# A change to a kernel

A Trainium2 kernel in raw Bass. Each change is traced through the code before it is run; then its result is given, and at the end why.

## The inputs

From the reference program:

~~~python
kernel_name = 'mk_decoder_postln_d4_seqx_r8_c3b6ec'
~~~

The reference program's inputs, by name, type and shape:

~~~text
x: float32 [8, 128, 256]
ctx_1024: float32 [8, 128, 128]
fside_BxSx2_0: float32 [8, 128, 2]
mask_BxS2_bf1: bool [8, 128]
L0_attn_Win: float32 [12320, 256]
L0_attn_Wout: float32 [256, 2048]
L0_attn_A_log: float32 [32]
L0_attn_dt_bias: float32 [32]
L0_attn_conv_w_x: float32 [32, 64, 4]
L0_attn_conv_w_b: float32 [32, 128, 4]
L0_attn_conv_w_c: float32 [32, 128, 4]
L0_xattn_Wq: float32 [256, 256]
L0_xattn_Wkv: float32 [128, 512]
L0_xattn_Wout: float32 [256, 256]
L0_xattn_bout: float32 [256]
L0_ffn_Wr: float32 [256, 8]
L0_ffn_br: float32 [8]
L0_ffn_Wd: float32 [8, 256, 16]
L0_ffn_bd: float32 [8, 16]
L0_ffn_Wu: float32 [8, 16, 256]
L0_ffn_bu: float32 [8, 256]
L1_attn_W_x: float32 [96, 256]
L1_attn_W_dt: float32 [256, 64]
L1_attn_b_dt: float32 [256]
L1_attn_A_log: float32 [256, 16]
L1_attn_D: float32 [256]
L1_xattn_Wq: float32 [256, 256]
L1_xattn_bq: float32 [256]
L1_xattn_Wk: float32 [128, 256]
L1_xattn_bk: float32 [256]
L1_xattn_Wv: float32 [128, 256]
L1_xattn_bv: float32 [256]
L1_xattn_Wkv_dca: float32 [128, 512]
L1_xattn_bkv_dca: float32 [512]
L1_xattn_qn_w: float32 [16]
L1_xattn_qn_b: float32 [16]
L1_xattn_kn_w: float32 [16]
L1_xattn_kn_b: float32 [16]
L1_xattn_kn_dca_w: float32 [16]
L1_xattn_kn_dca_b: float32 [16]
L1_xattn_Wo: float32 [256, 256]
L1_xattn_bo: float32 [256]
L1_ffn_w1: float32 [704, 256]
L1_ffn_w2: float32 [256, 704]
L1_ffn_w3: float32 [704, 256]
L2_attn_Wq: float32 [256, 256]
L2_attn_bq: float32 [256]
L2_attn_Wk: float32 [256, 256]
L2_attn_bk: float32 [256]
L2_attn_Wv: float32 [256, 256]
L2_attn_bv: float32 [256]
L2_attn_Wo: float32 [256, 256]
L2_attn_bo: float32 [256]
L2_xattn_Wq: float32 [256, 2048]
L2_xattn_Wk: float32 [128, 1024]
L2_xattn_Wv: float32 [128, 1024]
L2_xattn_Wo: float32 [2048, 256]
L2_ffn_weight: float32 [256, 256]
L2_ffn_scale: float32 [256]
L2_ffn_expert_masks: float32 [32, 256, 256]
L2_ffn_router_w: float32 [32, 256]
L3_attn_Wq: float32 [256, 256]
L3_attn_Wk: float32 [256, 256]
L3_attn_Wv: float32 [256, 256]
L3_attn_Wo: float32 [256, 256]
L3_xattn_Wq: float32 [256, 256]
L3_xattn_Wkv: float32 [128, 512]
L3_xattn_Wout: float32 [256, 256]
L3_xattn_bout: float32 [256]
L3_ffn_w_gate: float32 [704, 256]
L3_ffn_w_up: float32 [704, 256]
L3_ffn_w_down: float32 [256, 704]
L3_ffn_up_reorder_index: int32 [256]
L3_ffn_down_reorder_index: int32 [704]
~~~

## The kernel

This version passes the check below. Parts that the changes do not touch are left out, as marked.

~~~python
from collections import namedtuple
from contextlib import ExitStack
import numpy as np
import concourse.bass as bass
from concourse import mybir
F32 = mybir.dt.float32
F32R = mybir.dt.float32r
BF16 = mybir.dt.bfloat16
F16 = mybir.dt.float16
I32 = mybir.dt.int32
U16 = mybir.dt.uint16
ALU = mybir.AluOpType
ACT = mybir.ActivationFunctionType
AX = mybir.AxisListType
P = 128
B = 8
D = 256
DC = D // P
T = B * P
# ... lines 20 to 22 left out
HID = 704
# ... lines 24 to 28 left out
        self.sem = ctx.enter_context(nc.semaphore(name))
        self.base = 0
        self.here = 0
    def up(self, trips=1):
        self.here += trips
        return self.sem
    def at(self, n):
        return n + (self.base + CREDIT + 1)
# ... lines 37 to 41 left out
        self.sem = ctx.enter_context(nc.semaphore(name))
        self.n = 0
        self.loop = None
    def then(self, eng, ins):
        self.n += 1
        ins.then_inc(self.sem, 1)
        eng.wait_ge(self.sem, self.n if self.loop is None else self.loop + self.n)
    def enter(self, i, per_trip):
        self.before, self.per_trip = self.n, per_trip
# ... lines 51 to 79 left out
def pack_self_attention(i, pre, bias):
    out = [("wq", rows(i[pre + "Wq"].T)), ("wk", rows(i[pre + "Wk"].T)), ("wv", rows(i[pre + "Wv"].T)),
           ("wo", rows(i[pre + "Wo"].T))]
    if bias:
# ... lines 84 to 88 left out
def pack(i, name):
# ... lines 90 to 119 left out
        E, _, R = i[pre + "Wd"].shape
# ... lines 121 to 123 left out
    if name == "L1_attn":
        wx = i[pre + "W_x"].T
        bc = wx[:, RANK:]
        return [("wx_dt", rows(wx[:, :RANK])), ("wx_bc", rows(np.concatenate([bc, bc, bc], axis=1))), ("w_dt", i[pre + "W_dt"].T),
                ("b_dt", column(i[pre + "b_dt"])), ("a_log", rows(i[pre + "A_log"])), ("d", column(i[pre + "D"]))]
# ... lines 129 to 131 left out
    if name == "L2_ffn":
        return [("router", rows(i[pre + "router_w"].T)), ("weight", rows(i[pre + "weight"].T)), ("scale", everywhere(i[pre + "scale"]))]
# ... lines 134 to 178 left out
    return (chosen * 0x3F80).astype(np.uint16).reshape(P, 4 * P)
CONST16 = {"ident": (0, P), "ones": (P, P), "after_row": (2 * P, 4 * P), "before_row": (6 * P, 4 * P)}
def layout(parts):
    at, out = 0, {}
    for name, a in parts:
        out[name] = (at, a.shape[1])
        at += a.shape[1]
    return out, at
def joined(parts):
    return np.ascontiguousarray(np.concatenate([a if a.shape[0] == P else padded(a) for _, a in parts], axis=1))
ARENA = (4608, 10240)
# ... lines 190 to 196 stand in the diff
    "state_ready", "read_ready", "added", "mask_loaded0", "mask_loaded1", "mask_loaded2", "mask_loaded3",
    "expert_ready", "product_ready", "product_taken", "weights0", "weights1", "split_ready", "raw_ready", "tap_ready",
    "conv_ready", "conv_silu", "x_turned", "dtx_ready", "z_psum", "z_ready", "pair_ready", "decay_psum",
    "decays_ready", "cb_psum", "mixed_ready", "y_part", "y_copied", "square_ready", "gated_ready", "squares_summed",
    "sums_ready", "sums_used", "wq_ready", "wT_psum", "wT_ready", "spread_ready",
    "masked_ready", "limits_ready", "limitsT_psum", "limitsT_ready", "exponents_ready", "values_spread",
    "read_psum", "read_copied", "read_turned",
)
class Program:
    def __init__(self, nc, dram, layouts, out, ctx):
        self.nc, self.dram, self.layouts, self.out = nc, dram, layouts, out
        sb = lambda name, shape, dt=F32: ctx.enter_context(nc.sbuf_tensor(name, shape, dt))
        self.psum = ctx.enter_context(nc.psum_tensor("psum", [P, 8 * 512], F32))
        self.bank = [self.psum[:, n * 512:(n + 1) * 512] for n in range(8)]
        self.X = sb("X", [P, B, D])
        self.XT = sb("XT", [P, DC, T])
# ... lines 213 to 223 left out
        self.pool_chain = Chain(nc, ctx, "pool_chain")
        self.sub = 0
    def c(self, name):
        at, n = self.layouts["const"][0][name]
        return self.const[:, at:at + n]
    def c16(self, name):
        at, n = CONST16[name]
        return self.const16[:, at:at + n]
    def w(self, name):
        at, n = self.layouts[SUBLAYERS[self.sub]][0][name]
        return self.arena[self.sub % 2][:, at:at + n]
# ... lines 235 to 251 left out
def load_inputs(p, x, const):
    nc, s = p.nc, p.s
    with nc.Block(no_gpsimd_drain=True) as block:
# ... lines 255 to 263 left out
        def _(dve):
            for n, v in enumerate((1e-5, 1e-6, np.pi / 2)):
# ... lines 266 to 269 left out
            for q in range(4):
                cols = slice(q * P, (q + 1) * P)
                p.dve_chain.then(dve, nc.vector.tensor_tensor(p.c16("after_row")[:, cols], p.c("up_to"), p.c("ident"), ALU.subtract))
                nc.vector.tensor_scalar(p.c16("after_row")[:, cols], p.c16("after_row")[:, cols], NEG, None, ALU.mult)
                nc.vector.tensor_scalar(p.c16("before_row")[:, cols], p.c("up_to"), -NEG, NEG, ALU.mult, ALU.add)
    p.close()
def transpose_x(p):
    nc, s = p.nc, p.s
    with nc.Block(no_gpsimd_drain=True) as block:
        @block.tensor
        def _(pe):
            for b in range(B):
# ... lines 282 to 284 left out
                if b % 2:
                    ins.then_inc(s.xT_psum.up(), 1)
        @block.scalar
        def _(act):
            for j in range(B // 2):
                act.wait_ge(s.xT_psum.sem, s.xT_psum.at(j))
                xT_out(nc.scalar.copy, p, j, p.bank[j])
    p.close()
def xT_out(copy, p, j, bank):
    dst = p.XT[:, :, 2 * j * P:(2 * j + 2) * P].rearrange("p c (b t) -> p b c t", b=2)
    return copy(dst, bank[:, :].rearrange("p (b c t) -> p b c t", b=2, c=DC))
def epilogue(p, O=None, y=None, bias=None, last=False):
    nc, s, bank = p.nc, p.s, p.bank
    with ExitStack() as ctx, nc.Block(no_gpsimd_drain=True) as block:
# ... lines 299 to 307 left out
        def _(sync):
            if p.weights_total is not None:
                sync.wait_ge(s.weights_loaded.sem, p.weights_total)
            if last:
                for j in range(J):
                    sync.wait_ge(s.x_ready.sem, s.x_ready.at(j))
                    sync.dma_start(p.out[:, 2 * j:2 * j + 2, :], p.X[:, 2 * j:2 * j + 2, :]).then_inc(s.stored.up(16), 16)
                sync.wait_ge(s.stored.sem, s.stored.at(s.stored.here - 1))
        @block.tensor
        def _(pe):
            for j in range(J + 1):
                if O is not None and j < J:
# ... lines 320 to 324 left out
                    ins.then_inc(s.oT_psum.up(), 1)
                if j and (O is not None or y is not None):
                    if O is not None:
                        pe.wait_ge(s.oT_ready.sem, s.oT_ready.at(j - 1))
# ... lines 329 to 337 left out
            if not last:
                for j in range(J):
                    pe.wait_ge(s.x_ready.sem, s.x_ready.at(j))
# ... lines 341 to 345 left out
                    ins.then_inc(s.xT_psum.up(), 1)
        @block.scalar
        def _(act):
            if O is not None:
                for j in range(J):
                    act.wait_ge(s.oT_psum.sem, s.oT_psum.at(j))
                    nc.scalar.copy(OT[:, 2 * j:2 * j + 2, :, :].rearrange("p b c t -> p (b c t)"), bank[4 + j][:, :]
                                   ).then_inc(s.oT_ready.up(), 1)
            for j in range(J + 2):
                if j < J:
                    act.wait_ge(s.moments_ready.sem, s.moments_ready.at(j))
                    nc.scalar.activation(deviation[:, 2 * j:2 * j + 2], moments[:, 2 * j:2 * j + 2, 1], ACT.Sqrt, bias=p.tiny[:, 0:1]
                                         ).then_inc(s.deviation_ready.up(), 1)
                if j >= 2 and not last:
                    act.wait_ge(s.xT_psum.sem, s.xT_psum.at(j - 2))
                    xT_out(nc.scalar.copy, p, j - 2, bank[4 + j - 2])
        @block.vector
        def _(dve):
            then = lambda ins: p.dve_chain.then(dve, ins)
            src = p.X if added is None else added
            for j in range(J + 1):
                if j < J:
                    two = slice(2 * j, 2 * j + 2)
                    if added is not None:
                        if bias is not None:
                            dve.wait_ge(s.bias_added.sem, s.bias_added.at(j))
# ... lines 372 to 378 left out
                    ins.then_inc(s.moments_ready.up(), 1)
                if j:
                    two = slice(2 * j - 2, 2 * j)
                    dve.wait_ge(s.deviation_ready.sem, s.deviation_ready.at(j - 1))
# ... lines 383 to 386 left out
                    ins.then_inc(s.x_ready.up(), 1)
        @block.gpsimd
        def _(pool):
            if bias is not None:
                both = bias.rearrange("p (o n) -> p o n", o=1).broadcast_to([P, 2, D])
                for j in range(J):
                    nc.gpsimd.tensor_tensor(p.X[:, 2 * j:2 * j + 2, :], p.X[:, 2 * j:2 * j + 2, :], both, ALU.add
                                            ).then_inc(s.bias_added.up(), 1)
# ... lines 395 to 413 left out
def project(p, QT, KT, V, rope, cross, scale, biased, heads):
# ... lines 415 to 424 left out
    with ExitStack() as ctx, nc.Block(no_gpsimd_drain=True) as block:
# ... lines 426 to 438 left out
        def _(pe):
            for n, (name, k, _) in enumerate(kinds):
# ... lines 441 to 453 left out
                ins.then_inc(s.tile_ready.up(), 1)
        @block.scalar
        def _(act):
            for n, name, k in tiles.of("act"):
                act.wait_ge(s.tile_ready.sem, s.tile_ready.at(n))
# ... lines 459 to 465 left out
        def _(dve):
            for n, name, k in tiles.of("dve"):
                dve.wait_ge(s.tile_ready.sem, s.tile_ready.at(n))
# ... lines 469 to 490 left out
def attend(p, QT, KT, V, O, heads, causal=False, parts=((0, P),), beside=None):
# ... lines 492 to 502 left out
    with ExitStack() as ctx, nc.Block(no_gpsimd_drain=True) as block:
# ... lines 504 to 542 left out
        def _(pe):
# ... lines 544 to 578 left out
            def limit(u):
                pe.wait_ge(s.limitsT_ready.sem, s.limitsT_ready.at(u))
                for slot in range(4):
                    cols = slice(slot * P, (slot + 1) * P)
# ... lines 583 to 635 left out
        def _(act):
# ... lines 637 to 643 left out
            for u in range(U + 2):
# ... lines 645 to 649 left out
                if u < U:
# ... lines 651 to 653 left out
                    for k in range(2):
                        nc.scalar.activation(PT[:, u % 2, 2 * k:2 * k + 2, :, :].rearrange("p r h q -> p (r h q)"),
                                             p.psum[:, (2 + 2 * k) * 512:(4 + 2 * k) * 512], ACT.Exp).then_inc(s.probs_ready.up(), 1)
# ... lines 657 to 704 left out
def rope_tables(p, pos, ctxT):
    nc, s, bank = p.nc, p.s, p.bank
    with ExitStack() as ctx, nc.Block(no_gpsimd_drain=True) as block:
# ... lines 708 to 717 left out
        def _(pe):
# ... lines 719 to 722 left out
            ins.then_inc(s.tile_ready.up(), 1)
        @block.vector
        def _(dve):
            then = lambda ins: p.dve_chain.then(dve, ins)
            dve.wait_ge(s.tile_ready.sem, s.tile_ready.at(0))
            for half in range(2):
                cols = slice(half * 512, (half + 1) * 512)
# ... lines 730 to 735 left out
            ins.then_inc(s.x_ready.up(), 1)
        @block.scalar
        def _(act):
            act.wait_ge(s.x_ready.sem, s.x_ready.at(0))
# ... lines 740 to 751 left out
def two_part_attention(p):
# ... lines 753 to 755 left out
    with ExitStack() as ctx:
# ... lines 757 to 760 left out
        with ExitStack() as inner:
            sb2 = lambda name, shape, dt=F32: inner.enter_context(nc.sbuf_tensor(name, shape, dt))
            raw = [sb2("raw_q", [P, B, D]), sb2("raw_k", [P, B, D])]
# ... lines 764 to 771 left out
            with nc.Block(no_gpsimd_drain=True) as block:
# ... lines 773 to 787 left out
                def _(pe):
                    wq = p.wc("wq", DC)
                    for n, (kind, k) in enumerate(tiles):
# ... lines 791 to 806 left out
                        ins.then_inc(s.tile_ready.up(), 1)
                @block.vector
                def _(dve):
                    for n, (kind, k) in enumerate(tiles):
                        dve.wait_ge(s.tile_ready.sem, s.tile_ready.at(n))
# ... lines 812 to 815 left out
                        else:
                            bias = p.w("b" + kind).rearrange("p (o n) -> p o n", o=1).broadcast_to([P, 2, D])
# ... lines 818 to 824 left out
            with nc.Block(no_gpsimd_drain=True) as block:
                @block.vector
                def _(dve):
# ... lines 828 to 832 left out
                    for k in range(2):
                        then(nc.vector.tensor_reduce(mean[:, k, :], grouped(raw[k]), AX.X, ALU.add))
                        then(nc.vector.tensor_scalar(mean[:, k, :], mean[:, k, :], 1.0 / hd, None, ALU.mult))
                        nc.vector.tensor_tensor(grouped(raw[k]), grouped(raw[k]), wide(mean, k), ALU.subtract).then_inc(s.centred.up(), 1)
# ... lines 837 to 839 left out
                    for k in range(2):
                        dve.wait_ge(s.squared.sem, s.squared.at(k))
                        then(nc.vector.tensor_reduce(var[:, k, :], grouped(square[k]), AX.X, ALU.add))
                        nc.vector.tensor_scalar(var[:, k, :], var[:, k, :], 1.0 / hd, 1e-6, ALU.mult, ALU.add
                                                ).then_inc(s.moments_ready.up(), 1)
                    for k in range(2):
                        dve.wait_ge(s.deviation_ready.sem, s.deviation_ready.at(k))
                        then(nc.vector.reciprocal(var[:, k, :], var[:, k, :]))
                        dve.wait_ge(s.centred.sem, s.centred.at(k))
                        nc.vector.tensor_tensor(grouped(raw[k]), grouped(raw[k]), wide(var, k), ALU.mult).then_inc(s.x_ready.up(), 1)
                    for j in range(B // 2):
                        dve.wait_ge(s.xT_psum.sem, s.xT_psum.at(B // 2 + j))
# ... lines 852 to 857 left out
                def _(act):
# ... lines 859 to 862 left out
                    for k in range(2):
                        act.wait_ge(s.centred.sem, s.centred.at(k))
                        nc.scalar.activation(square[k][:, :, :], raw[k][:, :, :], ACT.Square).then_inc(s.squared.up(), 1)
                    for k in range(2):
                        act.wait_ge(s.moments_ready.sem, s.moments_ready.at(k))
                        nc.scalar.activation(var[:, k, :], var[:, k, :], ACT.Sqrt).then_inc(s.deviation_ready.up(), 1)
                    for j in range(B // 2):
                        act.wait_ge(s.xT_psum.sem, s.xT_psum.at(j))
# ... lines 871 to 874 left out
                def _(pe):
                    pe.wait_ge(s.sums_ready.sem, s.sums_ready.at(0))
                    nc.tensor.matmul(bank[0][:, 0:3], p.c("ones"), ternary.sums[:, :], start=True, stop=True).then_inc(s.spread_ready.up(), 1)
                    for n in range(8):
                        k, j = divmod(n, B // 2)
                        pe.wait_ge(s.x_ready.sem, s.x_ready.at(k))
# ... lines 881 to 884 left out
                        ins.then_inc(s.xT_psum.up(), 1)
# ... lines 886 to 888 left out
def grouped_attention(p):
# ... lines 890 to 893 left out
    with ExitStack() as ctx:
# ... lines 895 to 921 left out
        scale = float(P ** -0.5)
        with nc.Block(no_gpsimd_drain=True) as block:
# ... lines 924 to 936 left out
            def _(pe):
                for h in range(H):
# ... lines 939 to 941 left out
                    if h % 2:
                        ins.then_inc(s.tile_ready.up(), 1)
                pe.wait_ge(s.masked_ready.sem, s.masked_ready.at(0))
                pe.wait_ge(s.operands_ready.sem, s.operands_ready.at(0))
                for h in range(H):
# ... lines 947 to 951 left out
                    if h % 2:
                        ins.then_inc(s.tile_ready.up(), 1)
            @block.scalar
            def _(act):
                nc.scalar.copy(XT_hi[:, :, :], p.XT[:, :, :]).then_inc(s.x_ready.up(), 1)
                for j in range(H // 2):
                    act.wait_ge(s.tile_ready.sem, s.tile_ready.at(j))
                    nc.scalar.activation(M[:, 0, 2 * j:2 * j + 2, :, :].rearrange("p h c n -> p (h c n)"), bank[j][:, :], ACT.Copy, scale=scale
                                         ).then_inc(s.tile_out_act.up(), 1)
                for j in range(0, H // 2, 2):
                    act.wait_ge(s.tile_ready.sem, s.tile_ready.at(H // 2 + j))
                    nc.scalar.copy(onward[:, 2 * j:2 * j + 2, :].rearrange("p h n -> p (h n)"), bank[j][:, :])
            @block.vector
            def _(dve):
                dve.wait_ge(s.x_ready.sem, s.x_ready.at(0))
# ... lines 967 to 972 left out
                for j in range(1, H // 2, 2):
                    dve.wait_ge(s.tile_ready.sem, s.tile_ready.at(H // 2 + j))
                    nc.vector.tensor_copy(onward[:, 2 * j:2 * j + 2, :].rearrange("p h n -> p (h n)"), bank[j][:, :])
        p.close()
        with nc.Block(no_gpsimd_drain=True) as block:
            @block.sync
            def _(sync):
                p.load_next(sync)
                for n, (at, cols, _, _, _) in enumerate(fp8.jobs):
                    if n >= 2:
                        sync.wait_ge(s.wq_ready.sem, s.wq_ready.at(n - 2))
                    sync.dma_start(stage[:, n % 2, :cols], p.dram["L3_ffn"][:, at:at + cols]).then_inc(staged[n % 2].up(16), 16)
            @block.tensor
            def _(pe):
                x_part = lambda k, c, cols: (XT_hi[:, c, cols], XT_lo[:, c, cols])[k]
                ALL = [(km, kx, c) for km, kx in ((0, 0), (0, 1), (1, 0)) for c in range(DC)]
                def queries(j, t):
# ... lines 990 to 992 left out
                    cols = slice(2 * j * P, (2 * j + 2) * P)
# ... lines 994 to 997 left out
                    ins.then_inc(s.tile_ready.up(), 1)
# ... lines 999 to 1016 left out
                def read(n):
                    pe.wait_ge(s.probsT_ready.sem, s.probsT_ready.at(n))
                    if n >= 2:
                        pe.wait_ge(s.oT_ready.sem, s.oT_ready.at(n - 2))
                    nc.tensor.matmul(psumO[n % 2][:, :], values[:, n // G, :], probsT[:, n % 2, :], start=True, stop=True
                                     ).then_inc(s.pv_done.up(), 1)
                def onwards(n):
                    b, g = divmod(n, G)
                    pe.wait_ge(s.oT_ready.sem, s.oT_ready.at(n))
# ... lines 1026 to 1044 left out
            def _(act):
                nc.scalar.preload_act_table(ACT.Exp)
                for n in range(N + 3):
                    if n < N:
# ... lines 1049 to 1051 left out
                        for h in range(4):
                            ins = nc.scalar.activation(probs[:, n % 2, h, :], scores[n % 2][:, h * P:(h + 1) * P], ACT.Exp,
                                                       bias=negmax[:, n % 2, h:h + 1], accum_out=sums[:, n % 2, h:h + 1])
                        ins.then_inc(s.probs_ready.up(), 1)
                    if n >= 3:
# ... lines 1057 to 1059 left out
                        nc.scalar.copy(OT[:, (n - 3) % 2, :, :].rearrange("p h t -> p (h t)"), psumO[(n - 3) % 2][:, :]).then_inc(s.oT_ready.up(), 1)
            @block.vector
            def _(dve):
                then = lambda ins: p.dve_chain.then(dve, ins)
                then(nc.vector.memset(fp8.top[:, :], 1.0))
                def largest(n):
                    _, cols, K, _, _ = fp8.jobs[n]
# ... lines 1067 to 1072 left out
                def rounded(n):
                    _, cols, K, _, _ = fp8.jobs[n]
                    round_fp8(p, dve, fp8.of(n), stage[:K, n % 2, :cols], big[:K, :cols]).then_inc(s.wq_ready.up(), 1)
                def queries_out(j, t):
                    dve.wait_ge(s.tile_ready.sem, s.tile_ready.at(8 * j + t))
# ... lines 1078 to 1109 left out
class QuantisedWeights:
    def __init__(self, p, ctx):
        sb = lambda name, shape, dt=F32: ctx.enter_context(p.nc.sbuf_tensor(name, shape, dt))
        where = p.layouts["L3_ffn"][0]
        self.jobs, self.at, total = [], [], 0
        for which, name in enumerate(("gate", "up", "down")):
            for c in range(DC if name == "down" else HC):
                cols = HID if name == "down" else D
# ... lines 1118 to 1128 left out
    then = lambda ins: p.dve_chain.then(dve, ins)
# ... lines 1130 to 1137 left out
    then = lambda ins: p.dve_chain.then(dve, ins)
# ... lines 1139 to 1163 left out
        self.sums, self.scale, self.inv = sb("abs_sums", [P, 3]), sb("weight_scale", [P, 3]), sb("weight_inv", [P, 3])
# ... lines 1165 to 1173 left out
        then = lambda ins: self.p.dve_chain.then(dve, ins)
# ... lines 1175 to 1239 left out
def gated_ffn(p, fp8):
    nc, s, bank = p.nc, p.s, p.bank
    with ExitStack() as ctx:
# ... lines 1243 to 1253 left out
        up = sb("up", [P, 2, HID])
# ... lines 1255 to 1278 left out
        with nc.Block(no_gpsimd_drain=True) as block:
# ... lines 1280 to 1321 left out
            def _(act):
                nc.scalar.preload_act_table(ACT.Silu)
                with act.Fori(0, B // 2) as i:
                    for r in range(2):
# ... lines 1326 to 1331 left out
                        nc.scalar.activation(silu[:, r, :], gate[:, r, :] if fp8 else psum_gate, ACT.Silu,
                                             scale=xback[:, 0, bass.ds(n, 1)]).then_inc(s.silu_ready.up(4), 1)
# ... lines 1334 to 1389 left out
def state_space(p):
# ... lines 1391 to 1393 left out
    with ExitStack() as ctx:
        sb = lambda name, shape, dt=F32: ctx.enter_context(nc.sbuf_tensor("ssm_" + name, shape, dt))
        gated = sb("gated", [P, PAIRS, T])
        at = p.layouts[SUBLAYERS[p.sub + 1]][1]
# ... lines 1398 to 1405 left out
        with ExitStack() as inner:
            sb2 = lambda name, shape, dt=F32: inner.enter_context(nc.sbuf_tensor("ssm_" + name, shape, dt))
# ... lines 1408 to 1410 left out
            raw = spare(2, DC, 3 * P)
# ... lines 1412 to 1415 left out
            dtx = spare(2, B, P)
# ... lines 1417 to 1431 left out
            with ExitStack() as first, nc.Block(no_gpsimd_drain=True) as block:
# ... lines 1433 to 1457 left out
                def _(pe):
                    def project_z(g, b):
# ... lines 1460 to 1462 left out
                        if n == 0:
                            pe.wait_ge(s.x_ready.sem, s.x_ready.at(1))
# ... lines 1465 to 1476 left out
                    ins.then_inc(s.tile_ready.up(), 1)
# ... lines 1478 to 1483 left out
                    ins.then_inc(s.tile_ready.up(), 1)
# ... lines 1485 to 1487 left out
                def _(act):
                    nc.scalar.copy(XT_hi[:, :, :], p.XT[:, :, :]).then_inc(s.x_ready.up(), 1)
                    nc.scalar.activation(a[:, :], p.w("a_log"), ACT.Exp).then_inc(s.exp_ready.up(), 1)
# ... lines 1491 to 1493 left out
                    nc.scalar.activation(u[:, :, :], u[:, :, :], ACT.Exp).then_inc(s.exp_ready.up(), 1)
# ... lines 1495 to 1500 left out
                def _(dve):
                    then = lambda ins: p.dve_chain.then(dve, ins)
                    dve.wait_ge(s.x_ready.sem, s.x_ready.at(0))
                    nc.vector.tensor_tensor(XT_lo[:, :, :], p.XT[:, :, :], XT_hi[:, :, :].bitcast(F32), ALU.subtract).then_inc(s.x_ready.up(), 1)
                    dve.wait_ge(s.tile_ready.sem, s.tile_ready.at(0))
# ... lines 1506 to 1509 left out
                    dve.wait_ge(s.exp_ready.sem, s.exp_ready.at(1))
# ... lines 1511 to 1518 left out
                    dve.wait_ge(s.tile_ready.sem, s.tile_ready.at(1))
# ... lines 1520 to 1542 left out
            with nc.Block(no_gpsimd_drain=True) as block:
                @block.sync
                def _(sync):
                    def load(m, r, has_a, has_b, has_next, trips):
                        for half in range(2) if has_a else ():
# ... lines 1548 to 1553 left out
                            sync.dma_start(raw[:, half, :, :n], src).then_inc(weights_here[half].up(16 * trips), 16)
# ... lines 1555 to 1676 left out
                def _(act):
                    def step(m, r, has_a, has_b, has_next, trips):
# ... lines 1679 to 1689 left out
                        def decay(pair_m, g):
                            act.wait_ge(s.decay_psum.sem, s.decay_psum.at(pair_m * 4 + g))
                            act.wait_ge(s.y_part.sem, s.y_part.at(pair_m * 4 + (g - 4)))
                            nc.scalar.activation(decays[:, g, :], decay_bank(g)[:, :], ACT.Exp).then_inc(s.decays_ready.up(trips), 1)
# ... lines 1694 to 1713 left out
                        if has_b:
                            act.wait_ge(s.y_part.sem, s.y_part.at(m * 4 + -1))
                            act.wait_ge(s.gated_ready.sem, s.gated_ready.at(m + -2))
                            nc.scalar.copy(y_copy[:, :], p.psum[:, 4 * 512:6 * 512]).then_inc(s.y_copied.up(trips), 1)
                            act.wait_ge(s.squares_summed.sem, s.squares_summed.at(m + -2))
                            nc.scalar.activation(square[:, :], p.psum[:, 4 * 512:6 * 512], ACT.Square).then_inc(s.square_ready.up(trips), 1)
# ... lines 1720 to 1787 left out
        with nc.Block(no_gpsimd_drain=True) as block:
# ... lines 1789 to 1799 left out
            def _(dve):
                then = lambda ins: p.dve_chain.then(dve, ins)
                nc.vector.memset(zeros[:, :], 0.0).then_inc(s.added.up(), 1)
                nc.vector.tensor_scalar(squares[:, :, :], squares[:, :, :], 1.0 / 64, 1e-6, ALU.mult, ALU.add
                                        ).then_inc(s.moments_ready.up(), 1)
                dve.wait_ge(s.deviation_ready.sem, s.deviation_ready.at(0))
                then(nc.vector.reciprocal(squares[:, :, :], squares[:, :, :]))
                def scale(n):
                    if n >= 2:
                        dve.wait_ge(s.oT_psum.sem, s.oT_psum.at(n - 2))
# ... lines 1810 to 1815 left out
                for n in range(PAIRS):
                    dve.wait_ge(s.oT_ready.sem, s.oT_ready.at(n))
# ... lines 1818 to 1825 left out
            def _(pe):
# ... lines 1827 to 1830 left out
                def turn(n):
# ... lines 1832 to 1836 left out
                    ins.then_inc(s.oT_psum.up(), 1)
# ... lines 1838 to 1853 left out
            def _(act):
                act.wait_ge(s.moments_ready.sem, s.moments_ready.at(0))
                nc.scalar.activation(squares[:, :, :], squares[:, :, :], ACT.Sqrt).then_inc(s.deviation_ready.up(), 1)
                for n in range(PAIRS):
                    act.wait_ge(s.oT_psum.sem, s.oT_psum.at(n))
                    if n >= 2:
                        act.wait_ge(s.pv_done.sem, s.pv_done.at(n - 2))
                    nc.scalar.copy(scaledT[0][:, n % 2, :, :].rearrange("p b t -> p (b t)"), turned(n)).then_inc(s.oT_ready.up(), 1)
# ... lines 1862 to 1865 left out
def low_rank_experts(p):
    nc, s, bank = p.nc, p.s, p.bank
    E, R, K = 8, 16, 2
    BONUS = 3.0 * (1.0 - 1 / 625)
    with ExitStack() as ctx:
# ... lines 1871 to 1883 left out
        with nc.Block(no_gpsimd_drain=True) as block:
# ... lines 1885 to 1888 left out
            def _(pe):
                for b in range(B):
                    for c in range(DC):
                        ins = nc.tensor.matmul(bank[0][:, b * E:(b + 1) * E], p.XT[:, c, b * P:(b + 1) * P], wr[:, c, :],
                                               start=(c == 0), stop=(c == DC - 1))
                ins.then_inc(s.tile_ready.up(), 1)
                for b in range(B):
                    for c in range(DC):
                        ins = nc.tensor.matmul(bank[1 + b // 4][:, b % 4 * P:(b % 4 + 1) * P], p.XT[:, c, b * P:(b + 1) * P], wd[:, c, :],
                                               start=(c == 0), stop=(c == DC - 1))
                ins.then_inc(s.tile_ready.up(), 1)
# ... lines 1900 to 1908 left out
            def _(act):
                act.wait_ge(s.dt_ready.sem, s.dt_ready.at(0))
                nc.scalar.activation(gates[:, :, :], logits[:, :, :], ACT.Exp).then_inc(s.exp_ready.up(), 1)
                act.wait_ge(s.hT_psum.sem, s.hT_psum.at(0))
                nc.scalar.copy(gatesT[:, :], p.psum[:E, 3 * 512:5 * 512])
                act.wait_ge(s.hT_psum.sem, s.hT_psum.at(1))
                nc.scalar.copy(hT[:, :, :].rearrange("p b t -> p (b t)"), p.psum[:, 5 * 512:7 * 512])
            @block.vector
            def _(dve):
                then = lambda ins: p.dve_chain.then(dve, ins)
                dve.wait_ge(s.tile_ready.sem, s.tile_ready.at(0))
# ... lines 1920 to 1925 left out
                dve.wait_ge(s.exp_ready.sem, s.exp_ready.at(0))
# ... lines 1927 to 1935 left out
                flat = lambda a: a[:, :, :, :].rearrange("p b e f -> p b (e f)")
                then(nc.vector.tensor_tensor(flat(same), flat(same), p.c("earlier8").rearrange("p (o n) -> p o n", o=1).broadcast_to([P, B, E * E]), ALU.mult))
                then(nc.vector.tensor_tensor(flat(same), flat(same), flat(above), ALU.add))
# ... lines 1939 to 1944 left out
                dve.wait_ge(s.tile_ready.sem, s.tile_ready.at(1))
                dve.wait_ge(s.gates_ready.sem, s.gates_ready.at(0))
                then(nc.vector.tensor_tensor(h[:, :, :], p.psum[:, 512:3 * 512].rearrange("p (b n) -> p b n", b=B),
# ... lines 1948 to 1956 left out
def masked_experts(p):
# ... lines 1958 to 1960 left out
    with ExitStack() as ctx:
# ... lines 1962 to 1970 left out
        with ExitStack() as inner, nc.Block(no_gpsimd_drain=True) as block:
            sb2 = lambda name, shape, dt=F32: inner.enter_context(nc.sbuf_tensor(name, shape, dt))
            logits = sb2("logits32", [P, B, E])
            probs = sb2("probs32", [P, B, E])
            top = sb2("top32", [P, B])
            total = sb2("total32", [P, B])
            rounded = sb2("rounded", [P, DC * D])
# ... lines 1978 to 1982 left out
            def _(pe):
                for b in range(B):
                    for c in range(DC):
                        ins = nc.tensor.matmul(bank[0][:, b * E:(b + 1) * E], p.XT[:, c, b * P:(b + 1) * P], router[:, c, :],
                                               start=(c == 0), stop=(c == DC - 1))
                ins.then_inc(s.tile_ready.up(), 1)
            @block.scalar
            def _(act):
                act.wait_ge(s.dt_ready.sem, s.dt_ready.at(0))
                nc.scalar.activation(probs[:, :, :], logits[:, :, :], ACT.Exp).then_inc(s.exp_ready.up(), 1)
            @block.vector
            def _(dve):
                then = lambda ins: p.dve_chain.then(dve, ins)
                dve.wait_ge(s.tile_ready.sem, s.tile_ready.at(0))
# ... lines 1997 to 2002 left out
                then(nc.vector.tensor_copy(x16[:, 0, :, :], p.XT[:, :, :]))
                nc.vector.tensor_tensor(x16[:, 1, :, :], p.XT[:, :, :], x16[:, 0, :, :], ALU.subtract)
                nc.vector.memset(acc[:, :, :], 0.0)
                dve.wait_ge(s.exp_ready.sem, s.exp_ready.at(0))
# ... lines 2007 to 2061 left out
        with nc.Block(no_gpsimd_drain=True) as block:
            @block.vector
            def _(dve):
                scale = p.w("scale").rearrange("p (o n) -> p o n", o=1).broadcast_to([P, B, D])
                p.dve_chain.then(dve, nc.vector.tensor_tensor(acc[:, :, :], acc[:, :, :], scale, ALU.mult))
# ... lines 2067 to 2069 left out
def selective_scan(p):
    nc, s, bank = p.nc, p.s, p.bank
    with ExitStack() as ctx:
# ... lines 2073 to 2076 left out
        dtx = sb("dtx", [P, DC, T])
        a = sb("a", [P, DC, NS])
        selector = sb("selector", [96, 2 * NS, P], BF16)
        b_all = sb("b_all", [P, 2, T])
        decay = sb("decay", [P, 2, T])
        fed = sb("fed", [P, 2, T])
        state = sb("state", [P, 2, T])
        read = sb("read", [P, 2, DC, T])
        xy = sb("xy", [P, DC, T])
        wx_dt, wx_bc = p.wc("wx_dt", DC), p.wc("wx_bc", DC)
        cols = lambda half: slice(half * 512, (half + 1) * 512)
        with ExitStack() as inner, nc.Block(no_gpsimd_drain=True) as block:
# ... lines 2089 to 2094 stand in the diff
            @block.tensor
            def _(pe):
                for half in range(2):
                    for c in range(DC):
                        ins = nc.tensor.matmul(bank[half][:RANK, :], wx_dt[:, c, :], p.XT[:, c, cols(half)], start=(c == 0), stop=(c == DC - 1))
                ins.then_inc(s.tile_ready.up(), 1)
                for half in range(2):
                    for c in range(DC):
                        ins = nc.tensor.matmul(bank[2 + half][:96, :], wx_bc[:, c, :], p.XT[:, c, cols(half)], start=(c == 0), stop=(c == DC - 1))
                ins.then_inc(s.tile_ready.up(), 1)
                pe.wait_ge(s.dt_ready.sem, s.dt_ready.at(0))
                for c in range(DC):
                    for half in range(2):
                        ins = nc.tensor.matmul(bank[4 + 2 * c + half][:, :], p.w("w_dt")[:RANK, c * P:(c + 1) * P], dt_in[:, cols(half)],
                                               start=True, stop=True)
                ins.then_inc(s.tile_ready.up(), 1)
                pe.wait_ge(s.bc_out.sem, s.bc_out.at(0))
                pe.wait_ge(s.selector_ready.sem, s.selector_ready.at(0))
                for c in range(DC):
                    for half in range(2):
                        nc.tensor.matmul(bank[2 * c + half][:, :], p.c("ident"), read[:, 0, c, cols(half)], start=True, stop=False)
            @block.gpsimd
            def _(pool):
                nc.gpsimd.tensor_copy(selector[:, :, :], p.c("third")[:96, :2 * NS].rearrange("p (n o) -> p n o", o=1).broadcast_to([96, 2 * NS, P])
# ... lines 2119 to 2124 stand in the diff
                act.wait_ge(s.tile_ready.sem, s.tile_ready.at(0))
# ... lines 2126 to 2133 stand in the diff
                dve.wait_ge(s.tile_ready.sem, s.tile_ready.at(1))
                bc = p.psum[:96, 2 * 512:2 * 512 + T]
                then(nc.vector.tensor_copy(hi[:, :], bc))
                nc.vector.tensor_tensor(rest[:, :], bc, hi[:, :], ALU.subtract).then_inc(s.bc_out.up(), 1)
                dve.wait_ge(s.bc_out.sem, s.bc_out.at(0))
                then(nc.vector.tensor_copy(parts[:, :], hi[:, :]))
                then(nc.vector.tensor_copy(hi[:, :], rest[:, :]))
# ... lines 2141 to 2152 stand in the diff
            trips = NS // 2
            @block.gpsimd
            def _(pool):
                with pool.Fori(0, trips) as i:
                    for r in range(2):
                        n = i * 2 + r
                        for c in range(DC):
                            if c == 0:
                                pool.wait_ge(s.b_ready.sem, s.b_ready.at(n))
                            pool.wait_ge(s.state_ready.sem, s.state_ready.at(n * 2 + (c - 2)))
                            nc.gpsimd.tensor_tensor(fed[:, c, :], dtx[:, c, :], b_all[:, r, :], ALU.mult).then_inc(s.input_ready.up(trips), 1)
            @block.tensor
            def _(pe):
                def spread(n, k, times):
# ... lines 2167 to 2170 left out
                    for half in range(2):
                        ins = nc.tensor.matmul(bank[4 + 2 * k + half][:, :], selector[:, bass.ds(n + k * NS, 1), :].rearrange("p o m -> p (o m)"),
                                               parts[:, cols(half)], start=True, stop=True)
                    ins.then_inc((s.b_spread, s.c_spread)[k].up(times), 1)
                def add(n, r, times):
                    for c in range(DC):
                        pe.wait_ge(s.read_ready.sem, s.read_ready.at(n * 2 + c))
                        for half in range(2):
                            ins = nc.tensor.matmul(bank[2 * c + half][:, :], p.c("ident"), read[:, r, c, cols(half)], start=False, stop=False)
# ... lines 2180 to 2191 left out
                for c in range(DC):
                    for half in range(2):
                        ins = nc.tensor.matmul(bank[2 * c + half][:, :], p.c("ident"), p.XT[:, c, cols(half)], start=False, stop=True)
                ins.then_inc(s.y_ready.up(), 1)
            @block.scalar
            def _(act):
                with act.Fori(0, trips) as i:
                    for r in range(2):
# ... lines 2200 to 2202 left out
                        nc.scalar.copy(b_all[:, r, :], p.psum[:, 4 * 512:6 * 512]).then_inc(s.b_ready.up(trips), 1)
                        for c in range(DC):
                            act.wait_ge(s.state_ready.sem, s.state_ready.at(n * 2 + (c - 2)))
                            later = lambda a: a[:, c, :].rearrange("p (b t) -> p b t", t=P)[:, :, 1:]
                            nc.scalar.activation(later(decay), later(dt), ACT.Exp, scale=a[:, c, bass.ds(n, 1)]
                                                 ).then_inc(s.decay_ready.up(trips), 1)
                act.wait_ge(s.y_ready.sem, s.y_ready.at(0))
                nc.scalar.copy(xy[:, :, :].rearrange("p c t -> p (c t)"), p.psum[:, 0:4 * 512])
            @block.vector
            def _(dve):
                with dve.Fori(0, trips) as i:
                    for r in range(2):
                        n = i * 2 + r
                        for c in range(DC):
# ... lines 2217 to 2219 left out
                            nc.vector.tensor_tensor_scan(state[:, c, :], decay[:, c, :], fed[:, c, :], 0.0, ALU.mult, ALU.add
                                                         ).then_inc(s.state_ready.up(trips), 1)
                        for c in range(DC):
# ... lines 2223 to 2226 left out
                            nc.vector.tensor_tensor(read[:, r, c, :], state[:, c, :], p.psum[:, 6 * 512:8 * 512], ALU.mult
                                                    ).then_inc(s.read_ready.up(trips), 1)
        p.close()
        with nc.Block(no_gpsimd_drain=True) as block:
            @block.tensor
            def _(pe):
                for b in range(B):
                    for c in range(DC):
                        k = b % 2 * DC + c
                        ins = nc.tensor.transpose(bank[b // 2][:, k * P:(k + 1) * P], xy[:, c, b * P:(b + 1) * P], p.c("ident"))
                    if b % 2:
                        ins.then_inc(s.xT_psum.up(), 1)
            @block.scalar
            def _(act):
                for j in range(B // 2):
                    act.wait_ge(s.xT_psum.sem, s.xT_psum.at(j))
                    nc.scalar.copy(p.X[:, 2 * j:2 * j + 2, :].rearrange("p b n -> p (b n)"), bank[j][:, :])
        p.close()
        epilogue(p, last=p.last)
def log1p_terms(degree=9):
    cheb = np.polynomial.chebyshev
# ... lines 2248 to 2268 stand in the diff
        p = Program(nc, dram, layouts, out, ctx)
        p.subs, p.sub, p.weights_total = subs, subs[0], None
        with nc.Block(no_gpsimd_drain=True) as block:
            prime(p, block)
        load_inputs(p, dram["x"], dram["const"])
        transpose_x(p)
        for sub in subs:
            if sub == max(1, subs[0]):
                rope_tables(p, dram["pos"], dram["ctxT"])
            p.sub = sub
# ... lines 2279 to 2316 left out
~~~

## The check

Each version is built for the chip and then run in the instruction-level simulator with its race detector on. The run must end, and the outputs must be finite and agree with the reference within bounds. A version can fail by a data race, a semaphore race, a deadlock, NaN or inf, wrong values, a read of memory that it has not written, or a refusal by the build. The simulator fills memory that was never written with NaN and refuses most reads of bytes that still belong to an earlier tile. The race detector takes semaphore waits and drains, with what follows from them, as order. Queue order serves between TensorE's matmuls and transposes, except in the row-tile case below; on another engine it does not order a compute instruction's write after an earlier compute instruction's read, whatever the distance. It also counts as data races, when nothing orders them, two engines on one PSUM bank and 32-partition quadrant, reads included; two matmuls from different row tiles of one tiling mode into one bank and quadrant; and two Pool instructions in which different Q7 cores both read or both write the same 16 partitions, the cores being counted from each operand's start partition. A wait on an engine's compute instruction covers its earlier compute instructions. Most reads of SBUF or PSUM bytes last written under another tensor's name are refused, padding included.

## Change 1, to the kernel above

~~~diff
--- before.py
+++ after.py
@@ -190,7 +190,7 @@
 SIGNALS = (
     "weights_loaded", "loaded", "tile_ready", "tile_out_act", "tile_out_dve", "scores_ready", "negmax_ready",
     "probs_ready", "probsT_psum", "probsT_ready", "pv_done", "operands_ready", "out_ready", "y_ready",
-    "moments_ready", "deviation_ready", "bias_added", "x_ready", "xT_psum", "oT_psum", "oT_ready", "stored",
+    "moments_ready", "deviation_ready", "bias_added", "relu_ready", "terms_ready", "term_product", "term_added", "x_ready", "xT_psum", "oT_psum", "oT_ready", "stored",
     "scaled_ready", "xqT_psum", "xqT_ready", "gu_ready", "gu_taken", "gate_scaled", "silu_ready", "hq_ready",
     "hqT_psum", "hqT_ready", "gates_ready", "exp_ready", "h_ready", "hT_psum", "dt_ready", "ln_ready",
     "selector_ready", "bc_out", "centred", "squared", "b_spread", "c_spread", "b_ready", "decay_ready", "input_ready",
@@ -2089,6 +2089,12 @@
             sb2 = lambda name, shape, dt=F32: inner.enter_context(nc.sbuf_tensor(name, shape, dt))
             rest = sb2("bc_rest", [96, T])
             hi = sb2("bc_hi", [96, T], BF16)
+            flat = lambda a: a[:, :, :].rearrange("p c t -> p (c t)")
+            terms = log1p_terms()
+            constant = sb2("terms", [P, len(terms)])
+            SHARE = 1536
+            of_dve, of_pool = (slice(0, T), slice(T, SHARE)), [slice(SHARE + k * 256, SHARE + (k + 1) * 256) for k in range(2)]
+            dt_of, u_of = lambda cols: flat(dt)[:, cols], lambda cols: flat(state)[:, cols]
             @block.sync
             def _(sync):
                 p.load_next(sync)
@@ -2119,6 +2125,26 @@
                                       )
                 nc.gpsimd.tensor_tensor(read[:, 0, :, :], p.XT[:, :, :], p.w("d").rearrange("p (c o) -> p c o", o=1).broadcast_to([P, DC, T]),
                                         ALU.mult).then_inc(s.selector_ready.up(), 1)
+                for k, v in enumerate(terms):
+                    ins = nc.gpsimd.memset(constant[:, k:k + 1], v)
+                ins.then_inc(s.terms_ready.up(), 1)
+                then = lambda ins: p.pool_chain.then(pool, ins)
+                pool.wait_ge(s.exp_ready.sem, s.exp_ready.at(1))
+                for k in range(2):
+                    ins = nc.gpsimd.tensor_scalar(dt_of(of_pool[k]), u_of(of_pool[k]), terms[-1], terms[-2], ALU.mult, ALU.add)
+                then(ins)
+                for n in range(len(terms) - 1):
+                    for k in range(2):
+                        if n:
+                            pool.wait_ge(s.term_added.sem, s.term_added.at(2 * n - 2 + k))
+                        nc.gpsimd.tensor_tensor(dt_of(of_pool[k]), dt_of(of_pool[k]), u_of(of_pool[k]), ALU.mult).then_inc(s.term_product.up(), 1)
+                pool.wait_ge(s.relu_ready.sem, s.relu_ready.at(0))
+                for k in range(2):
+                    pool.wait_ge(s.term_product.sem, s.term_product.at(2 * (len(terms) - 2) + k))
+                    ins = nc.gpsimd.tensor_tensor(dt_of(of_pool[k]), dt_of(of_pool[k]), flat(xy)[:, of_pool[k]], ALU.add)
+                then(ins)
+                for k in range(2):
+                    nc.gpsimd.tensor_tensor(flat(dtx)[:, of_pool[k]], dt_of(of_pool[k]), flat(p.XT)[:, of_pool[k]], ALU.mult)
             @block.scalar
             def _(act):
                 then = lambda ins: p.act_chain.then(act, ins)
@@ -2126,8 +2152,20 @@
                 nc.scalar.copy(dt_in[:, :], p.psum[:RANK, 0:T]).then_inc(s.dt_ready.up(), 1)
                 then(nc.scalar.activation(a[:, :, :].rearrange("p c n -> p (c n)"), p.w("a_log"), ACT.Exp))
                 then(nc.scalar.mul(a[:, :, :], a[:, :, :], -1.0))
-                softplus_act(p, act, state[:, :, :])
-                nc.scalar.preload_act_table(ACT.Exp)
+                act.wait_ge(s.tile_ready.sem, s.tile_ready.at(2))
+                raw = lambda c: p.psum[:, (4 + 2 * c) * 512:(6 + 2 * c) * 512]
+                for c in range(DC):
+                    then(nc.scalar.activation(state[:, c, :], raw(c), ACT.Abs, bias=p.w("b_dt")[:, c:c + 1]))
+                    nc.scalar.activation(state[:, c, :], state[:, c, :], ACT.Exp, scale=-1.0).then_inc(s.exp_ready.up(), 1)
+                for c in range(DC):
+                    ins = nc.scalar.activation(xy[:, c, :], raw(c), ACT.Relu, bias=p.w("b_dt")[:, c:c + 1])
+                ins.then_inc(s.relu_ready.up(), 1)
+                act.wait_ge(s.terms_ready.sem, s.terms_ready.at(0))
+                for n in range(len(terms) - 2):
+                    for k in range(2):
+                        act.wait_ge(s.term_product.sem, s.term_product.at(2 * n + k))
+                        nc.scalar.activation(dt_of(of_pool[k]), dt_of(of_pool[k]), ACT.Identity, bias=constant[:, len(terms) - 3 - n:len(terms) - 2 - n]
+                                             ).then_inc(s.term_added.up(), 1)
             @block.vector
             def _(dve):
                 then = lambda ins: p.dve_chain.then(dve, ins)
@@ -2141,12 +2179,13 @@
                 then(nc.vector.tensor_tensor(rest[:, :], rest[:, :], hi[:, :], ALU.subtract))
                 nc.vector.tensor_copy(parts[32:64, :], hi[32:64, :])
                 nc.vector.tensor_copy(parts[64:96, :], rest[64:96, :])
-                dve.wait_ge(s.tile_ready.sem, s.tile_ready.at(2))
-                for c in range(DC):
-                    ins = nc.vector.tensor_scalar(xy[:, c, :], p.psum[:, (4 + 2 * c) * 512:(6 + 2 * c) * 512], p.w("b_dt")[:, c:c + 1], None, ALU.add)
-                then(ins)
-                softplus_dve(p, dve, dt[:, :, :], xy[:, :, :], state[:, :, :])
-                then(nc.vector.tensor_tensor(dtx[:, :, :], dt[:, :, :], p.XT[:, :, :], ALU.mult))
+                for c, cols_of in enumerate(of_dve):
+                    dve.wait_ge(s.exp_ready.sem, s.exp_ready.at(c))
+                    softplus_terms(then, nc.vector, dt_of(cols_of), u_of(cols_of))
+                dve.wait_ge(s.relu_ready.sem, s.relu_ready.at(0))
+                for cols_of in of_dve:
+                    then(nc.vector.tensor_tensor(dt_of(cols_of), dt_of(cols_of), flat(xy)[:, cols_of], ALU.add))
+                    nc.vector.tensor_tensor(flat(dtx)[:, cols_of], dt_of(cols_of), flat(p.XT)[:, cols_of], ALU.mult)
                 nc.vector.memset(decay[:, :, :].rearrange("p c (b t) -> p (c b) t", t=P)[:, :, 0:1], 0.0)
         p.close()
         with nc.Block(no_gpsimd_drain=True) as block:
@@ -2248,21 +2287,15 @@
     u = (np.cos(np.pi * (np.arange(degree + 1) + 0.5) / (degree + 1)) + 1) / 2
     fit = np.polynomial.chebyshev.Chebyshev(cheb.chebfit(2 * u - 1, np.log1p(u) / u, degree), domain=[0, 1])
     return [float(c) for c in fit.convert(kind=np.polynomial.Polynomial, domain=[-1, 1], window=[-1, 1]).coef]
-def softplus_act(p, act, u):
-    act.wait_ge(p.s.exp_ready.sem, p.s.exp_ready.at(0))
-    p.nc.scalar.activation(u, u, ACT.Exp).then_inc(p.s.exp_ready.up(), 1)
-def softplus_dve(p, dve, out, x, u):
-    nc, s = p.nc, p.s
-    nc.vector.scalar_tensor_tensor(u, x, -1.0, x, ALU.mult, ALU.min).then_inc(s.exp_ready.up(), 1)
-    dve.wait_ge(s.exp_ready.sem, s.exp_ready.at(1))
-    softplus_rest(p, dve, out, x, u)
+def softplus_terms(then, engine, out, u):
+    c = log1p_terms()
+    then(engine.tensor_scalar(out, u, c[-1], None, ALU.mult))
+    for k in c[-2::-1]:
+        then(engine.scalar_tensor_tensor(out, out, k, u, ALU.add, ALU.mult))
 def softplus_rest(p, dve, out, x, u):
     nc = p.nc
     then = lambda ins: p.dve_chain.then(dve, ins)
-    c = log1p_terms()
-    then(nc.vector.tensor_scalar(out, u, c[-1], None, ALU.mult))
-    for k in c[-2::-1]:
-        then(nc.vector.scalar_tensor_tensor(out, out, k, u, ALU.add, ALU.mult))
+    softplus_terms(then, nc.vector, out, u)
     then(nc.vector.scalar_tensor_tensor(out, x, 0.0, out, ALU.max, ALU.add))
 def build(nc, dram, layouts, out, subs):
     with ExitStack() as ctx:
~~~

### Trace

1. Hunks in order.
- SIGNALS gains `relu_ready`, `terms_ready`, `term_product`, `term_added`.
- The first block of `selective_scan` gains `constant` [P, 10] and column splits of the flattened [P, 2048] `dt` and `state`. DVE gets 0:1024 and 1024:1536. Pool gets 1536:1792 and 1792:2048.
- Pool fills `constant`, runs its share of the polynomial, adds `xy` and writes its `dtx` columns.
- ACT reads banks 4-7 for Abs and Relu, writes `state` and `xy`, and adds the polynomial constants into Pool's `dt` columns.
- DVE no longer reads banks 4-7. It evaluates its own columns and writes its `dtx` share.
- `softplus_act` and `softplus_dve` go, and `softplus_terms` is factored out of `softplus_rest`.

2. Does anything still call the removed helpers? In `state_space`, ACT prints its own `activation(u, u, Exp)` and DVE its own `wait_ge(exp_ready.at(1))`, so the pair is written out there. `softplus_rest` keeps its signature and does the same arithmetic. The remaining omitted lines cannot be checked.

3. Python and space. `dt_of, u_of = lambda cols: ..., lambda cols: ...` parses as a pair of lambdas. `log1p_terms()` with degree 9 gives ten floats, so `constant` costs 40 bytes per partition plus any padding. Four more semaphores are added. The printed names come to roughly a hundred, below the 256 on the core, of which some are reserved.

4. Is the formula right? Earlier, u = exp(min(-x, x)) and the result was max(x, 0) plus u times the polynomial. Now ACT computes `Abs(raw + b)`, then `Exp` with scale -1.0, giving exp(-|x|). Relu(raw + b) gives max(x, 0). The same value results. `then(...Abs...)` makes ACT wait before the in-place Exp reads `state`.

5. PSUM. ACT waits `tile_ready.at(2)`, which PE raises on the last matmul into banks 4-7. PE then waits `bc_out` and `selector_ready` and writes banks 0-3. Could those writes collide with ACT's long reads? `raw(0)` spans banks 4-5 and `raw(1)` banks 6-7, so the banks differ. ACT's earlier read of banks 0-1 precedes `dt_ready`, which PE has waited on. DVE's reads of banks 2-3 end before its `bc_out` increment. DVE no longer touches banks 4-7, so no reader pair shares a bank.

6. Signals from ACT. Exp on c=0 raises `exp_ready` to `at(0)`, and c=1 to `at(1)`. Total increments stay two, now both from ACT in its queue. DVE's first slice 0:1024 is exactly `state[:, 0, :]`, guarded by `at(0)`. Its slice 1024:1536 lies in `state[:, 1, :]`, guarded by `at(1)`. Pool waits `at(1)`, and its columns are in c=1. The second Relu increments `relu_ready`, which covers the first. Both consumers wait for it before reading `xy`.

7. Pool start. Each `tensor_scalar` writes dt = c9*u + c8, and `then(ins)` waits on the second, covering both. Operands are SBUF with immediates, so Pool's ban on PSUM is kept. All these new operands start at partition 0, so each Q7 core stays on its own 16 partitions. The Trainium skill (GPSIMD Engine Reference) warns only of stale bytes written by a different core, and a completion wait is present here anyway.

8. Loop by hand, `len(terms) - 1` = 9 trips.
- n=0: products 0 and 1, (c9 u + c8)u on each slice, with no wait beyond the chain.
- ACT n=0 waits `term_product.at(0)` and `at(1)`, and adds `constant[:, 7:8]`, raising `term_added` to `at(0)`, `at(1)`.
- Pool n=1 waits `at(0)`, `at(1)`, which matches.
- Middle, n=4: Pool waits `term_added.at(6+k)`, raised by ACT n=3 after adding c4. Its products are 8 and 9. ACT n=4 waits those and adds column 10-3-4 = 3.
- ACT's last trip, n=7: waits 14+k, adds column 0, raises additions 14, 15.
- Pool's last trip, n=8: waits `at(14+k)`, raises products 16, 17.
- The final loop waits `term_product.at(16+k)`, the last product of that slice.

There are 18 products and 16 additions, and every wait index exists. The sequence multiplies once more after c0, as `softplus_terms` does.

9. Could Pool and ACT touch the same slice unordered? For slice k, product n precedes addition n through `term_product`, and addition n precedes product n+1 through `term_added`. Slice 1's work is on disjoint bytes. This hand-over orders both the reads and the in-place writes.

10. Constants. Ten memsets precede `terms_ready`, attached to the last. ACT waits on it before its first Identity, and that wait covers the earlier nine. The fp32 [P, 1] SBUF bias is the pointer form that ScalarE accepts. Abs, Relu and Identity are cheap functions that the ScalarE page places in every table set.

11. Deadlock? Pool raises `selector_ready` and `terms_ready` before waiting for `exp_ready`. ACT raises both `exp_ready` and `relu_ready` before waiting for constants or products. PE reaches `tile_ready.at(2)` with only `dt_ready` from ACT. No cycle forms.

12. DVE. Each polynomial step goes through `then`. The add into `dt` is waited before the multiply into `dtx`. The last `dtx` multiply and `memset(decay)` write different tensors. DVE's `dt` columns stop at 1536, where Pool's begin. The unions cover 0:2048 for both `dt` and `dtx`.

13. What of Pool's final writes? The last two Pool instructions write `flat(dtx)[:, of_pool[k]]` with no increment. The next block's Pool reads `dtx[:, c, :]` after waits on ACT's `b_ready`, which do not themselves name those writes. The order therefore comes from the block end. The block carries `no_gpsimd_drain=True`, and its exit code and `p.close()` are not printed. The described all-engine barrier is a drain and wait across five engines, which would include Pool. If the flag removed that drain as well, the read would race. This is the one open place. Later waits on `input_ready` cover older Pool reads of `XT`, `xy` and `state`, but the first `fed` read itself depends on the barrier. Each core reads its own partitions there, so values would be intact on that path.

14. Lost orders. The old `exp_ready` exchange between DVE and ACT is replaced whole. `preload_act_table` affects time only, and Exp in the next block can load its table. The next block's scan rewrites `state` after Pool's last u-read, which is already waited through `term_product.at(17)`.

15. Weighing. Arithmetic, counts, banks and hand-over of each slice agree. The riskiest new access is Pool's unsignalled `dtx` write, read in the next block and closed only by the end-of-block barrier. A data race there is the leading alternative. The in-place hand-over is closed by `pool.wait_ge(s.term_added.sem, s.term_added.at(2 * n - 2 + k))`. The forecast is a pass.

Verdict before the run: it passes the check (chance of passing: 80 in 100).

### Result

The version failed with a data race.

~~~text
RaceCondition: Single-core race (core 0)
READ(dtx) without proper synchronization with prior op WRITE(dtx) which is Pool instruction #335, but this READ is only synchronized with Pool instructions through #334.
Prior Instruction I-5401 :  PL TensorTensor wait:S[pool_chain]>=101 out=[dt.float32@dtx_set+1536:[[2048, 128], [1, 256]]] in=[dt.float32@dt_set+1536:[[2048, 128], [1, 256]], dt.float32@XT_set+1536:[[2048, 128], [1, 256]]] op=AluOpType.mult 
Current Instruction I-5559 :  PL TensorTensor wait:S[state_ready]>=R[Pool_tmp_5556] out=[dt.float32@fed_set+1024:[[2048, 128], [1, 1024]]] in=[dt.float32@dtx_set+1024:[[2048, 128], [1, 1024]], dt.float32@b_all_set:[[2048, 128], [1, 1024]]] op=AluOpType.mult  update:S[input_ready]++1
~~~

## Trying a fix

Step 13 left this place open. Pool instruction #335 is the k=0 `dtx` write at column 1536, issued after `pool_chain` reached 101. The next block's `fed` multiply reads `dtx` from column 1024, covered only through #334. Both final writes need a completion wait.

~~~diff
--- before.py
+++ after.py
@@ -2145,5 +2145,6 @@
                 then(ins)
                 for k in range(2):
-                    nc.gpsimd.tensor_tensor(flat(dtx)[:, of_pool[k]], dt_of(of_pool[k]), flat(p.XT)[:, of_pool[k]], ALU.mult)
+                    ins = nc.gpsimd.tensor_tensor(flat(dtx)[:, of_pool[k]], dt_of(of_pool[k]), flat(p.XT)[:, of_pool[k]], ALU.mult)
+                then(ins)
             @block.scalar
             def _(act):
~~~

The added `then(ins)` increments `pool_chain` on the k=1 multiply and makes Pool wait for it, which covers the k=0 multiply too. Every later `dtx` read by Pool then follows both writes. The chain counts its own increment, nothing is allocated, and no other engine waits on it, so no cycle arises. The remaining risk is a second fault that the first race hid in later blocks or in numerical agreement. Chance of passing: 91 in 100.

The patched version passed the check.

The run confirms that one completion wait on Pool's second `dtx` multiply covers both writes, and that no second fault was hidden; the patched version was not run on a chip. The patch cures the fault and keeps the whole change. It gives up only the overlap of Pool's last multiplies with its exit from the block. That no other engine waits on `pool_chain` is likely, since it rests partly on left-out lines.

## Why change 1 failed

The deciding rule comes from the check's text: outside TensorE, order needs a semaphore wait or a drain, even between two Pool instructions. The block is opened with `no_gpsimd_drain=True`, and the run showed that leaving it did not complete Pool's tail. Before the change DVE wrote all of `dtx` under `then(...)`. Harm on a chip is unclear: each core reads back its own 16 partitions.

The trace in hindsight. Step 13 found the right access and closed it wrongly. It said that the order "therefore comes from the block end" and relied on a five-engine drain that no printed line places there. The printed `no_gpsimd_drain=True` points to an omitted Pool drain, and the two last Pool multiplies carried neither `then_inc` nor `then`. Those lines spoke for the race, which step 13 itself named as the outcome if the drain was gone, although the block's exit code and `p.close()` are not printed.

Step 13 also went too far with "values would be intact": a warning about different cores does not establish that for one core. Step 15 repeated the assumption by calling the write "closed only by the end-of-block barrier". The counts in step 8 hold: 18 products, 16 additions, last indices 17 and 15.

To carry over. When work moves to Pool in a block opened with `no_gpsimd_drain=True`, check that a completion wait or a drain orders its last reads and writes before any conflicting access in the next block, even if that access is Pool's own.
